# A change to a kernel

A Trainium2 kernel in raw Bass. Each change is traced through the code before it is run; then its result is given, and at the end why.

## The inputs

From the reference program:

~~~python
kernel_name = 'mk_prb_d1_jaxref_r8_17d16a'
~~~

The reference program's inputs, by name, type and shape:

~~~text
L0_attn_hidden_states: float32 [2, 2048, 256]
L0_attn_slope_rate: float32 [16, 1, 1]
L0_attn_w_qkv: float32 [6144, 256]
L0_attn_w_gate: float32 [2048, 256]
L0_attn_w_out: float32 [256, 2048]
L0_attn_norm_w: float32 [2048]
L0_ffn_router_w: float32 [256, 64]
L0_ffn_router_bias: float32 [64]
L0_ffn_wg: float32 [64, 256, 64]
L0_ffn_wu: float32 [64, 256, 64]
L0_ffn_wd: float32 [64, 64, 256]
L0_ffn_swg: float32 [2, 256, 256]
L0_ffn_swu: float32 [2, 256, 256]
L0_ffn_swd: float32 [2, 256, 256]
~~~

## The kernel

This version passes the check below. Parts that the changes do not touch are left out, as marked.

~~~python
from contextlib import ExitStack
import concourse.bass as bass
from concourse import mybir
F32 = mybir.dt.float32
F32R = mybir.dt.float32r
BF16 = mybir.dt.bfloat16
I32 = mybir.dt.int32
U32 = mybir.dt.uint32
ALU = mybir.AluOpType
ACT = mybir.ActivationFunctionType
AX = mybir.AxisListType
P = 128
B, N, D = 2, 2048, 256
T = B * N
KD = D // P
NH, HD = 16, 128
SB = 512
NSB = T // SB
CH = SB // P
SB_PER_SEQ = N // SB
NT = T // P
E, F, TOPK = 64, 64, 4
SLOT_TILES = T * TOPK // P + E
S, HS = 2, 256
FT = S * HS // P
LN_EPS = 1e-5
RMS_EPS = 1e-6
NSTEP = NH * NSB
SW = 2 * KD * 512 + FT * D
PLAIN, GATHER = 2, 8
RA, RB = 8, 8
RMS_PARTS = ((0, 8), (8, 28), (28, 32))
RING = 3
assert PLAIN == 2
NPAIR = SLOT_TILES // 2
assert NPAIR == 2 * (GATHER - PLAIN) * NSB and NT == CH * (NH - GATHER)
WE = KD * 2 * F
assert 2 * F == P
SHARED_COLS = (slice(0, 2 * KD * 512), slice(2 * KD * 512, SW))
RMS_BANK = (0, 5, 0)
TURN = ((6, 7), (1, 2))
GU = ((4, 5), (0, 1))
LINKS = 9
WC = KD * 4 * P
TAB = 2 * P + 2
def lightning_moe(nc, x, slope, wqkv, wgate, wout, norm_w, router_w, router_bias,
                  wexp, wdown, swg, swu, swd, out):
    xn_dram = nc.dram_tensor("xn_rows", [T, D], F32, kind="Internal").ap()
    slot_x = nc.dram_tensor("slot_x", [SLOT_TILES * P, D], F32, kind="Internal").ap()
    slot_y = nc.dram_tensor("slot_y", [SLOT_TILES * P, D], F32, kind="Internal").ap()
    tab_dram = nc.dram_tensor("decay_tables", [NH, P, TAB], F32, kind="Internal").ap()
    part = nc.dram_tensor("part", [T, D], F32, kind="Internal").ap()
    part2 = nc.dram_tensor("part2", [T, D], F32, kind="Internal").ap()
    top = ExitStack()
    with top:
        def sem(name):
            return top.enter_context(nc.semaphore(name))
        def sb_in(stack):
            return lambda name, shape, dt=F32: stack.enter_context(nc.sbuf_tensor(name, shape, dt))
        bank = [top.enter_context(nc.psum_tensor(f"bank{i}", [P, 512], F32)) for i in range(8)]
# ... lines 61 to 104 left out
        res_a = keep("res_a", [P, RA, D])
        with ExitStack() as st:
            sb = sb_in(st)
            sraw = sb("sraw", [P, SW])
# ... lines 109 to 158 left out
        kT = keep("kT", [P, SB])
        kv = keep("kv", [P, CH, 2 * HD])
        qT = keep("qT", [P, SB])
        tg = keep("tg", [P, SB])
        kp = keep("kp", [P, SB])
        sm = keep("sm", [P, SB])
        qp = keep("qp", [P, SB])
        state = keep("state", [P, CH, HD])
        o2 = keep("o2", [P, SB])
        og = keep("og", [P, SB])
# ... lines 169 to 229 left out
        wh_ready = sem("wh_ready")
        w_ready = sem("w_ready")
        zeroed = sem("zeroed")
        k_mm = sem("k_mm")
# ... lines 234 to 252 left out
        sm_ready = sem("sm_ready")
        state_step = sem("state_step")
        state_zero = sem("state_zero")
        acc_added = sem("acc_added")
        og_ready = sem("og_ready")
# ... lines 258 to 295 left out
        def at(ap, i):
            rest = " ".join("abc"[1:len(ap.shape) - 1])
            return ap[bass.ds(i, 1)].rearrange(f"o a {rest} -> (o a) {rest}")
        def at_col(tensor, i):
            return tensor[:, bass.ds(i, 1), :].rearrange("p o n -> p (o n)")
        def chunks(ap):
            return ap.rearrange("p (c m) -> p c m", c=CH)
        def per_chunk(ap):
            return ap.unsqueeze(1).to_broadcast([P, CH, ap.shape[-1]])
        def heads(eng, first_pair, last_pair, head):
            with eng.Fori(first_pair, last_pair) as hp:
                for par in range(2):
                    head(2 * hp + par, par)
        def first_phase_stored(eng):
            eng.wait_ge(part_stored, 16 * NSB)
            eng.wait_ge(xn_stored, 16 * NSB)
            eng.wait_ge(slots_zero, 16 * NSB)
            eng.wait_ge(tab_stored, 16)
        def last_rows(t, n):
            return res_a[:, t:t + n, :] if t < RA else res_b[:, t - RA:t - RA + n, :]
        block = top.enter_context(nc.Block())
        @block.sync
        def _(sp):
# ... lines 319 to 331 left out
            def store_rows(g):
                sp.wait_ge(xn_ready, CH * (g + 1))
                sp.dma_start(xn_grp[g], xn[:]).then_inc(xn_stored, 16)
            def group(g):
                if g < NSB - 1:
                    store_rows(g + 1)
                sp.wait_ge(part_ready, CH * (g + 1))
                if g < NSB - RING:
                    sp.dma_start(xin[g % RING][:], x_grp[g + RING]).then_inc(x_loaded[g % RING], 16)
                sp.dma_start(part_grp[g], res4[:]).then_inc(part_stored, 16)
# ... lines 342 to 346 left out
            def load_head(h):
                w = raw[:, 0:WC].rearrange("p (k n) -> p k n", k=KD)
                sp.dma_start(w[:, :, 0:3 * HD], at(wqkv, h)).then_inc(raw_loaded, 16)
                sp.dma_start(w[:, :, 3 * HD:4 * HD], at(wgate, h)).then_inc(raw_loaded, 16)
                sp.dma_start(raw[:, WC:WC + D], at(wout, h)).then_inc(raw_loaded, 16)
                sp.dma_start(raw[:, WC + D:WC + D + 1], at(norm_w, h)).then_inc(raw_loaded, 16)
                sp.dma_start(raw[:, WC + D + 1:], at(tab_dram, h)).then_inc(raw_loaded, 16)
            def next_head(h):
                sp.wait_ge(w_ready, h + 1)
                load_head((h + 1) % NH)
            sp.wait_ge(tab_stored, 16)
            load_head(0)
            for g in range(NSB - 2, NSB):
                group(g)
            def load_rows_to_scatter(first, last):
                with sp.Fori(first, last) as q:
                    for r in range(CH):
                        sp.wait_ge(scattered[r], 16 * TOPK * q)
                        sp.dma_start(xs[r // 2][:, r % 2, :], at(xn_tile, q * CH + r)).then_inc(row_loaded[r], 16)
# ... lines 366 to 371 left out
            def load_rows(q, r):
                sp.dma_start(xs[r][:], at(slot_x_pair, q)).then_inc(pair_loaded[r], 16)
            def load_experts(q, r):
                for j in range(2):
                    e = sp.value_load(etab[0:1, bass.ds(q * 2 + j, 1)], min_val=0, max_val=E - 1)
                    sp.dma_start(we[r][:, j, :], at(wexp, e)).then_inc(pair_loaded[r], 16)
                    sp.dma_start(wd[r][j * F:(j + 1) * F, :], at(wdown, e)).then_inc(pair_loaded[r], 16)
            def expert_step(m, more):
                for r in range(2):
                    q = 2 * m + r
                    sp.wait_ge(y_mm, q + 1)
                    if more:
                        load_rows(q + 2, r)
                        load_experts(q + 2, r)
                    sp.wait_ge(ys_ready, q + 1)
                    sp.dma_start(at(slot_y_pair, q), ys[r][:]).then_inc(y_stored[r], 16)
# ... lines 388 to 394 left out
            def expert_head(h, par):
                with sp.Fori(0, NSB) as b:
                    expert_step((h - PLAIN) * NSB + b, True)
                next_head(h + 1)
            heads(sp, PLAIN // 2, GATHER // 2 - 1, expert_head)
            expert_head(GATHER - 2, 0)
            m = (GATHER - 1 - PLAIN) * NSB
            with sp.Fori(0, NSB - 1) as b:
                expert_step(m + b, True)
            expert_step(m + NSB - 1, False)
            for r in range(2):
                sp.wait_ge(y_stored[r], 16 * NPAIR // 2)
            def gather_head(h, par):
                next_head(h)
                t0 = (h - GATHER) * CH
                for c2 in range(2):
                    for r in range(2):
                        sp.wait_ge(part2_stored[r], 16 * ((h - GATHER) * 2 + c2))
                        sp.dma_start(xr[r][:], at(part_tile, t0 + 2 * c2 + r)).then_inc(xr_loaded[r], 16)
                    for r in range(2):
                        sp.wait_ge(summed, TOPK * (t0 + 2 * c2 + r + 1))
                        sp.dma_start(at(part2_tile, t0 + 2 * c2 + r), xr[r][:]).then_inc(part2_stored[r], 16)
# ... lines 417 to 431 left out
        def _(pool):
# ... lines 433 to 446 left out
            def deviations(g):
                pool.wait_ge(var_ready, g + 1)
                pool.tensor_tensor(rs[:], ve[:], mhalf[:], ALU.pow).then_inc(rstd_ready, 1)
            def normalise(g):
                deviations(g)
                pool.wait_ge(rstd_ready, g + 1)
                pool.wait_ge(xn_stored, 16 * g)
                pool.wait_ge(xT_mm, g)
                pool.nop(nofuse=True)
                for c in range(CH):
                    pool.tensor_scalar(xn[:, c, :], xin[g % RING][:, c, :], mv[:, c, 0:1], rs[:, c:c + 1],
                                       ALU.subtract, ALU.mult).then_inc(xn_ready, 1)
            deviations(0)
            pool.wait_ge(tables, 2)
# ... lines 461 to 470 left out
            def scatter_row(q, r):
                pool.wait_ge(pos_ready, q + 1)
                pool.wait_ge(scattered[r], 16 * TOPK * q)
                pool.nop(nofuse=True)
                pool.tensor_copy(cur_pos[r][:], at_col(pos, q * CH + r)).then_inc(idx_copied, 1)
                pool.wait_ge(idx_copied, q * CH + r + 1)
                pool.wait_ge(row_loaded[r], 16 * (q + 1))
                pool.nop(nofuse=True)
                for k in range(TOPK):
                    pool.indirect_dma_start(out=slot_x, out_offset=bass.IndirectOffsetOnAxis(cur_pos[r][:, k:k + 1], 0),
                                            in_=xs[r // 2][:, r % 2, :], in_offset=None).then_inc(scattered[r], 16)
            with pool.Fori(0, NT // CH) as q:
                for r in range(CH):
                    scatter_row(q, r)
            for r in range(2):
                pool.wait_ge(y_stored[r], 16 * NPAIR // 2)
            with pool.Fori(0, NT // 2) as q:
                for r in range(2):
                    t = q * 2 + r
# ... lines 490 to 496 left out
                    for k in range(TOPK):
                        pool.indirect_dma_start(out=yk[r][:, k, :], out_offset=None, in_=slot_y,
                                                in_offset=bass.IndirectOffsetOnAxis(picked[r][:, k:k + 1], 0)).then_inc(gathered[r], 16)
            for j, (lo, hi) in enumerate(RMS_PARTS):
# ... lines 501 to 503 left out
        def _(act):
            def rows_T(g):
                act.wait_ge(xT_mm, g + 1)
                act.wait_ge(shl_ready, FT * g)
                act.nop(nofuse=True)
                for k in range(KD):
                    act.copy(xh[:, k, bass.ds(g * SB, SB)], bank[k][:]).then_inc(xh_ready, 1)
                for k in range(KD):
                    act.copy(xf[:, k, :], bank[k][:]).then_inc(xf_ready, 1)
# ... lines 513 to 516 left out
            def split_shared(i):
                part_cols = SHARED_COLS[i]
                act.wait_ge((sraw_loaded, sdown_loaded)[i], (64, 16)[i])
                act.copy(swh[:, part_cols], sraw[:, part_cols]).then_inc(swh_ready, 1)
# ... lines 521 to 526 left out
                def gate(ft):
                    act.wait_ge(sgu_mm, g * FT + ft + 1)
                    if ft == 0:
                        act.wait_ge(logits_mm, g + 1)
                    act.activation(ssg[ft % 2], bank[GU[ft % 2][0]][:], ACT.Silu).then_inc(ssg_ready, 1)
                def high(ft):
                    act.wait_ge(sh_ready, g * FT + ft + 1)
                    if ft == 0:
                        act.wait_ge(down_mm, 2 * g)
                    act.copy(shh[:, ft, :], sh[ft % 2]).then_inc(shh_ready, 1)
# ... lines 537 to 548 left out
            act.wait_ge(dve_const, 5)
            with act.Fori(0, NSB - 1) as g:
                group(g, True)
            def split_high_in(h, par):
                act.wait_ge(raw_loaded, 80 * (h + 1))
                act.copy(wh[par][:, 0:WC], raw[:, 0:WC]).then_inc(wh_ready, 1)
            def split_high_out(h, par):
                act.wait_ge(wos_ready, h + 1)
                act.copy(wh[par][:, WC:WC + D], wos[:]).then_inc(wh_ready, 1)
            def load_tokens(low, b):
                src = (xh, xl)[low][:, :, bass.ds(b * SB, SB)]
                act.copy(xc[low][:], src).then_inc(xc_ready, 1)
            def step(i, b_next, experts, next_weights=()):
                m = 2 * (i - PLAIN * NSB)
                def turned(r):
                    act.wait_ge(xsT_mm, m + r + 1)
                    act.copy(xsT[:].rearrange("p j k m -> p (j k m)"), bank[6][:]).then_inc(xsT_ready, 1)
                def silu_pair(r):
                    act.wait_ge(gu_mm, m + r + 1)
                    act.activation(sg[F:2 * F, :], bank[7][0:F, 0:2 * P], ACT.Silu).then_inc(sg_ready, 1)
                def result(r):
                    act.wait_ge(y_mm, m + r + 1)
                    act.wait_ge(y_stored[r], 8 * m)
                    for j in range(2):
                        ins = act.copy(ys[r][:, j, :], bank[6 + j][:, 0:D])
                    ins.then_inc(ys_ready, 1)
                if experts:
                    turned(0)
                act.wait_ge(k_mm, i + 1)
                act.activation(kv[:, 0:2, :].rearrange("p c n -> p (c n)"), bank[0][:], ACT.Silu).then_inc(k_silu, 1)
                act.wait_ge(v_mm, i + 1)
                act.activation(kv[:, 2:4, :].rearrange("p c n -> p (c n)"), bank[1][:], ACT.Silu).then_inc(v_silu, 1)
                if experts:
                    silu_pair(0)
                act.wait_ge(q_mm, i + 1)
                act.activation(qT[:], bank[2][:], ACT.Silu).then_inc(q_silu, 1)
                act.wait_ge(kT_mm, i + 1)
                act.copy(kT[:], bank[3][:]).then_inc(kT_ready, 1)
                if experts:
                    result(0)
                act.wait_ge(v_mm, i + 1)
                load_tokens(0, b_next)
                if experts:
                    turned(1)
                act.wait_ge(g_mm, i + 1)
                act.wait_ge(og_ready, i)
                act.activation(tg[:], bank[0][:], ACT.Tanh, scale=0.5).then_inc(tanh_done, 1)
                if experts:
                    silu_pair(1)
                load_tokens(1, b_next)
                if experts:
                    result(1)
                if next_weights:
                    first_phase_stored(act)
                    split_high_in(*next_weights)
                act.wait_ge(o_mm, i + 1)
                act.wait_ge(ssq_added, i)
                act.activation(o2[:], bank[5][:], ACT.Square).then_inc(o2_ready, 1)
                if next_weights:
                    split_high_out(*next_weights)
                act.wait_ge(og_ready, i + 1)
                act.copy(ogh[:], og[:]).then_inc(ogh_ready, 1)
# ... lines 611 to 618 left out
            act.activation(lc[:].rearrange("p t e -> p (t e)"), lc[:].rearrange("p t e -> p (t e)"), ACT.Exp).then_inc(pr_ready, 1)
            def head(experts):
                def run(h, par):
                    step(h * NSB, 1, experts, (h + 1, 1 - par))
                    with act.Fori(1, NSB - 1) as b:
                        step(h * NSB + b, b + 1, experts)
                    step(h * NSB + NSB - 1, 0, experts)
                return run
            for h in range(PLAIN):
                head(False)(h, h % 2)
# ... lines 629 to 633 left out
        def _(dve):
# ... lines 635 to 639 left out
            dve.wait_ge(pool_step, 7)
            dve.tensor_scalar(ns_all[:], slope_b[:], -1.0, None, ALU.mult).then_inc(route, 1)
            dve.tensor_scalar(dm0[:], dm[:], 0.0, None, ALU.max).then_inc(dve_const, 1)
            dve.wait_ge(route, 1)
            dve.tensor_tensor(karg[:], kcol[:], ns_all[:], ALU.mult).then_inc(dve_const, 1)
            NCONST = 1
            def decay_args(cols_, row):
                return dve.tensor_tensor(tab[:, :, cols_], row.unsqueeze(1).to_broadcast([P, NH, P]),
                                         ns_all[:].unsqueeze(2).to_broadcast([P, NH, P]), ALU.mult)
            decay_args(slice(P, 2 * P), mrow[:]).then_inc(dve_const, 1)
            def statistics(g, q, u):
                dve.wait_ge(x_loaded[u], 16 * (q + 1))
                dve.wait_ge(xn_ready, CH * g)
                for c in range(CH):
                    dve.bn_stats(stat[:, c, :], xin[u][:, c, :]).then_inc(stats_done, 1)
                dve.wait_ge(stats_done, CH * (g + 1))
                dve.nop(nofuse=True)
                for c in range(CH):
                    dve.bn_aggr(mv[:, c, :], stat[:, c, :]).then_inc(aggr_done, 1)
                dve.wait_ge(aggr_done, CH * (g + 1))
                dve.tensor_scalar(ve[:], mv[:, :, 1], LN_EPS, None, ALU.add).then_inc(var_ready, 1)
            def rows_low(g):
                dve.wait_ge(xf_ready, KD * (g + 1))
                dve.nop(nofuse=True)
                for k in range(KD):
                    dve.tensor_tensor(xl[:, k, bass.ds(g * SB, SB)], bank[k][:],
                                      xh[:, k, bass.ds(g * SB, SB)].bitcast(F32), ALU.subtract).then_inc(xl_ready, 1)
            def shared_rest(i):
                part_cols = SHARED_COLS[i]
                dve.wait_ge(swh_ready, i + 1)
                dve.tensor_tensor(swl[:, part_cols], sraw[:, part_cols], swh[:, part_cols].bitcast(F32), ALU.subtract).then_inc(swl_ready, 1)
# ... lines 671 to 673 left out
            for c in range(CH):
                dve.tensor_scalar(xn[:, c, :], xin[0][:, c, :], mv[:, c, 0:1], rs[:, c:c + 1],
                                  ALU.subtract, ALU.mult).then_inc(xn_ready, 1)
            shared_rest(0)
            dve.wait_ge(dve_const, 3)
# ... lines 679 to 683 left out
            def group(g, q, u, more):
                n = [0]
                def link(ins):
                    n[0] += 1
                    ins.then_inc(route, 1)
                    dve.wait_ge(route, NCONST + g * LINKS + n[0])
                def shared(ft):
                    j = g * FT + ft
                    dve.wait_ge(ssg_ready, j + 1)
                    if ft >= 2:
                        dve.wait_ge(shl_ready, j - 1)
                    dve.tensor_tensor(sh[ft % 2], ssg[ft % 2], bank[GU[ft % 2][1]][:], ALU.mult).then_inc(sh_ready, 1)
                def shared_low(ft):
                    j = g * FT + ft
                    dve.wait_ge(shh_ready, j + 1)
                    dve.tensor_tensor(shl[:, ft, :], sh[ft % 2], shh[:, ft, :].bitcast(F32), ALU.subtract).then_inc(shl_ready, 1)
# ... lines 700 to 702 left out
                dve.tensor_tensor(lc[:, bass.ds(g * CH, CH), :], lg, mx[:].unsqueeze(2).to_broadcast([P, CH, E]), ALU.subtract).then_inc(lc_ready, 1)
                link(dve.tensor_tensor(lgb[:], lg, per_chunk(rbias[:]), ALU.add))
                dve.nop(nofuse=True)
                for c in range(CH):
                    ins = dve.max(m8[:, c, :], lgb[:, c, :])
                    link(ins) if c == CH - 1 else None
                dve.nop(nofuse=True)
                for c in range(CH):
                    ins = dve.max_index(i8[:, c, :], m8[:, c, :], lgb[:, c, :])
                    link(ins) if c == CH - 1 else None
                idx = idxf[:, bass.ds(g * CH * TOPK, CH * TOPK)]
                link(dve.tensor_copy(idx.rearrange("p (c k) -> p c k", c=CH), i8[:, :, 0:TOPK]))
# ... lines 715 to 723 left out
                dve.nop(nofuse=True)
                with nc.allow_low_precision(reason="counts below 256 are exact"):
                    dve.tensor_reduce(mask[:], oh[:].rearrange("p (c k) e -> p c e k", k=TOPK), AX.X, ALU.add).then_inc(mask_ready, 1)
                shared_low(2)
                shared(3)
# ... lines 729 to 732 left out
                prod4 = prod[:].rearrange("p (c k) e -> p c k e", k=TOPK)
                link(dve.tensor_tensor(prod4, oh4, rk.unsqueeze(2).to_broadcast([P, CH, TOPK, E]), ALU.mult))
                dve.nop(nofuse=True)
                link(dve.tensor_reduce(rank[:, bass.ds(g * CH * TOPK, CH * TOPK)], prod[:], AX.X, ALU.add))
                link(dve.tensor_reduce(mgrp[:], mask[:].rearrange("p c e -> p e c"), AX.X, ALU.add))
                dve.tensor_tensor(macc[:], macc[:], mgrp[:], ALU.add).then_inc(macc_ready, 1)
                assert n[0] == LINKS, n
                if more:
                    rows_low(g + 1)
                dve.wait_ge(part_stored, 16 * g)
                for c in range(CH):
                    dve.wait_ge(down_mm, 2 * g + c // 2 + 1)
                    half = (c % 2) * D
                    dve.tensor_tensor(res4[:, c, :], xin[u][:, c, :], bank[6 + c // 2][:, half:half + D],
                                      ALU.add).then_inc(part_ready, 1)
            def scale_out(h):
                dve.wait_ge(raw_loaded, 80 * (h + 1))
                dve.tensor_scalar(wos[:], raw[:, WC:WC + D], raw[:, WC + D:WC + D + 1], 0.5,
                                  ALU.mult, ALU.mult).then_inc(wos_ready, 1)
            def split_low_in(h, par):
                dve.wait_ge(wh_ready, 2 * (h + 1))
                dve.tensor_tensor(wl[par][:, 0:WC], raw[:, 0:WC], wh[par][:, 0:WC].bitcast(F32), ALU.subtract)
            def split_low_out(h, par):
                dve.tensor_tensor(wl[par][:, WC:WC + D], wos[:], wh[par][:, WC:WC + D].bitcast(F32), ALU.subtract)
                dve.tensor_copy(hc[par][:], raw[:, WC + D + 1:]).then_inc(w_ready, 1)
            with dve.Fori(0, NSB // RING) as q:
                for u in range(RING):
                    group(q * RING + u, q, u, True)
# ... lines 761 to 766 left out
            def link(ins):
                done[0] += 1
                ins.then_inc(base_step, 1)
                dve.wait_ge(base_step, done[0])
            dve.wait_ge(tot_mm, 1)
            dve.tensor_scalar(tot_a[:], bank[3][:, CH * E:CH * E + E], float(P - 1), None, ALU.add).then_inc(counted, 1)
            dve.wait_ge(counted, 1)
            link(dve.tensor_single_scalar(tot_s[:], tot_a[:], P.bit_length() - 1, ALU.logical_shift_right))
            link(dve.tensor_copy(cnt[:], tot_s[:]))
            link(dve.tensor_tensor_scan(incl[:], cnt[:], zero_e[:], 0.0, ALU.add, ALU.add))
            link(dve.tensor_tensor(base[:], incl[:], cnt[:], ALU.subtract))
            link(dve.tensor_scalar(base2[:], base[:], float(P), None, ALU.mult))
            for j in range(2):
                link(dve.tensor_scalar(le[:, j, :], incl[:], tcol[:, j:j + 1], None, ALU.is_le))
            link(dve.tensor_reduce(ecol[:], le[:], AX.X, ALU.add))
            dve.tensor_scalar(ecl[:], ecol[:], float(E - 1), None, ALU.min).then_inc(ecl_ready, 1)
            def side(n, ins):
                ins.then_inc(side_step, 1)
                dve.wait_ge(side_step, n)
            def one_hot(n, b):
                idx = idxf[:, bass.ds(b * CH * TOPK, CH * TOPK)]
                side(n + 1, dve.tensor_tensor(oh[:], iota_e[:].unsqueeze(1).to_broadcast([P, CH * TOPK, E]),
                                              idx.unsqueeze(2).to_broadcast([P, CH * TOPK, E]), ALU.is_equal))
            def choose(n, values):
                side(n + 2, dve.tensor_tensor(prod[:].rearrange("p (c k) e -> p c k e", k=TOPK),
                                              oh[:].rearrange("p (c k) e -> p c k e", k=TOPK), values, ALU.mult))
            def place_first(b):
                one_hot(3 * b, b)
            def place_next(b):
                choose(3 * b, base2[:].unsqueeze(1).unsqueeze(1).to_broadcast([P, CH, TOPK, E]))
            def place_last(b):
                side(3 * b + 3, dve.tensor_reduce(posf[:], prod[:], AX.X, ALU.add))
                dve.nop(nofuse=True)
                dve.tensor_tensor(pos[:, bass.ds(b * CH, CH), :].rearrange("p t k -> p (t k)"), posf[:],
                                  rank[:, bass.ds(b * CH * TOPK, CH * TOPK)], ALU.add).then_inc(pos_ready, 1)
            def weigh_first(b):
                one_hot(3 * NSB + 4 * b, b)
            def weigh_next(b):
                choose(3 * NSB + 4 * b, lc[:, bass.ds(b * CH, CH), :].unsqueeze(2).to_broadcast([P, CH, TOPK, E]))
            def weigh_last(b):
                dve.nop(nofuse=True)
                side(3 * NSB + 4 * b + 3, dve.tensor_reduce(pk[:, bass.ds(b * CH, CH), :].rearrange("p c k -> p (c k)"), prod[:], AX.X, ALU.add))
                dve.nop(nofuse=True)
                side(3 * NSB + 4 * b + 4, dve.tensor_reduce(z[:, bass.ds(b * CH, CH)], lc[:, bass.ds(b * CH, CH), :], AX.X, ALU.add))
            def weights():
                n = 7 * NSB
                side(n + 1, dve.reciprocal(zi[:], z[:]))
                side(n + 2, dve.tensor_tensor(pz[:], pk[:], zi[:].unsqueeze(2).to_broadcast([P, NT, TOPK]), ALU.mult))
                side(n + 3, dve.tensor_reduce(ps4[:], pz[:], AX.X, ALU.add))
                side(n + 4, dve.reciprocal(pi4[:], ps4[:]))
                dve.tensor_tensor(wgt[:], pz[:], pi4[:].unsqueeze(2).to_broadcast([P, NT, TOPK]), ALU.mult).then_inc(wgt_ready, 1)
            def add_out(i, b_prev, start=False):
                if start:
                    first_phase_stored(dve)
                for k in range(KD):
                    dve.wait_ge(out_mm, KD * i + k + 1)
                    dve.wait_ge(acc_added, KD * i + k)
                    a = acc[:, k, bass.ds(b_prev * SB, SB)]
                    if start:
                        dve.tensor_copy(a, bank[3 + k][:]).then_inc(acc_added, 1)
                    else:
                        dve.tensor_tensor(a, a, bank[3 + k][:], ALU.add).then_inc(acc_added, 1)
            def step(i, b, b_prev, par, experts, zero_count=None, beside=(), next_weights=(), next_out=None, start=False):
                m = 2 * (i - PLAIN * NSB)
                dkT = per_chunk(hc[par][:, 0:P])
                qd = per_chunk(hc[par][:, P:2 * P])
                kd, bd = hc[par][:, 2 * P:2 * P + 1], hc[par][:, 2 * P + 1:2 * P + 2]
                def gated(r):
                    dve.wait_ge(sg_ready, m + r + 1)
                    for j in range(2):
                        dve.tensor_tensor(hT[j * F:(j + 1) * F, :], sg[F:2 * F, j * P:(j + 1) * P],
                                          bank[7][F:2 * F, j * P:(j + 1) * P], ALU.mult).then_inc(hT_ready, 1)
                if beside:
                    beside[0](b)
                if zero_count is not None:
                    dve.wait_ge(state_step, 4 * i)
                    dve.memset(state[:, 0, :], 0.0).then_inc(state_zero, 1)
                if experts:
                    gated(0)
                if zero_count is not None:
                    dve.wait_ge(state_zero, zero_count)
                dve.wait_ge(q_silu, i + 1)
                dve.tensor_tensor(chunks(qp[:]), chunks(qT[:]), qd, ALU.mult).then_inc(qp_ready, 1)
                dve.wait_ge(v_silu, i + 1)
                dve.tensor_scalar(chunks(kp[:]), kv[:, :, 0:HD], kd, None, ALU.mult).then_inc(kp_ready, 1)
                if beside:
                    beside[1](b)
                if next_weights:
                    split_low_in(*next_weights)
                if next_out is not None:
                    scale_out(next_out)
                dve.wait_ge(s_mm, i + 1)
                dve.tensor_tensor(chunks(sm[:]), chunks(bank[1][:]), dkT, ALU.mult).then_inc(sm_ready, 1)
                if experts:
                    gated(1)
                dve.wait_ge(kv_mm, i + 1)
                for c in range(CH - 1):
                    dve.wait_ge(state_step, 4 * i + c)
                    dve.scalar_tensor_tensor(state[:, c + 1, :], state[:, c, :], bd, chunks(bank[2][:])[:, c, :],
                                             ALU.mult, ALU.add).then_inc(state_step, 1)
                add_out(i, b_prev, start)
                if beside:
                    beside[2](b)
                if next_weights:
                    split_low_out(*next_weights)
                dve.wait_ge(o_mm, i + 1)
                dve.wait_ge(state_step, 4 * i + CH - 1)
                dve.scalar_tensor_tensor(state[:, 0, :], state[:, CH - 1, :], bd, chunks(bank[2][:])[:, CH - 1, :],
                                         ALU.mult, ALU.add).then_inc(state_step, 1)
                dve.wait_ge(tanh_done, i + 1)
                dve.wait_ge(o2_ready, i + 1)
                dve.scalar_tensor_tensor(og[:], tg[:], 1.0, bank[5][:], ALU.add, ALU.mult).then_inc(og_ready, 1)
                dve.wait_ge(ssq_added, i)
                q = ssq[:, bass.ds(b * SB, SB)]
                if start:
                    dve.tensor_copy(q, o2[:]).then_inc(ssq_added, 1)
                else:
                    dve.tensor_tensor(q, q, o2[:], ALU.add).then_inc(ssq_added, 1)
                dve.wait_ge(ogh_ready, i + 1)
                dve.tensor_tensor(ogl[:], og[:], ogh[:].bitcast(F32), ALU.subtract).then_inc(ogl_ready, 1)
            def combine(t, n, r):
                dve.wait_ge(summed, TOPK * t)
                dve.nop(nofuse=True)
                dve.tensor_copy(cols[:], at_col(wgt, t)).then_inc(cols_ready, 1)
                dve.wait_ge(cols_ready, t + 1)
                dve.wait_ge(xr_loaded[r], 16 * (n + 1))
                dve.wait_ge(gathered[r], 16 * TOPK * (n + 1))
                for k in range(TOPK):
                    dve.wait_ge(summed, TOPK * t + k)
                    dve.scalar_tensor_tensor(xr[r][:], yk[r][:, k, :], cols[:, k:k + 1], xr[r][:],
                                             ALU.mult, ALU.add).then_inc(summed, 1)
            def head(experts, gather, beside=(), start=False):
                def run(h, par):
                    t0 = (h - GATHER) * CH
                    n0 = (h - GATHER) * 2
                    step(h * NSB, 0, NSB - 1, par, experts, 2 * h + 1, beside, (), h + 1, start)
                    for b in range(1, SB_PER_SEQ) if gather else ():
                        combine(t0 + b - 1, n0 + (b - 1) // 2, (b - 1) % 2)
                        step(h * NSB + b, b, b - 1, par, experts)
                    if not gather:
                        with dve.Fori(1, SB_PER_SEQ) as b:
                            step(h * NSB + b, b, b - 1, par, experts, None, beside, (), None, start)
                    b = SB_PER_SEQ
                    if gather:
                        combine(t0 + CH - 1, n0 + 1, 1)
                    step(h * NSB + b, b, b - 1, par, experts, 2 * h + 2, beside, (h + 1, 1 - par), None, start)
                    with dve.Fori(SB_PER_SEQ + 1, NSB) as b:
                        step(h * NSB + b, b, b - 1, par, experts, None, beside, (), None, start)
                return run
            dve.wait_ge(k_mm, 1)
            head(False, False, (place_first, place_next, place_last), True)(0, 0)
            dve.wait_ge(etab_mm, 1)
            dve.tensor_copy(etab[:], bank[6][0:1, 0:2 * P]).then_inc(routed, 1)
            dve.wait_ge(pr_ready, 1)
            head(False, False, (weigh_first, weigh_next, weigh_last))(1, 1)
            weights()
            dve.wait_ge(wgt_ready, 1)
            heads(dve, PLAIN // 2, GATHER // 2, head(True, False))
            heads(dve, GATHER // 2, NH // 2, head(False, True))
            def mean_squares(j):
                lo, hi = RMS_PARTS[j]
                dve.wait_ge(rms_mm, j + 1)
                dve.tensor_scalar(rmsv[:, lo:hi], bank[RMS_BANK[j]][:, lo:hi], 1.0 / (NH * HD), RMS_EPS,
                                  ALU.mult, ALU.add).then_inc(rmsv_ready, 1)
            mean_squares(0)
            mean_squares(1)
            for b in range(NSB):
                if b == 1:
                    add_out(NSTEP, NSB - 1)
                    mean_squares(2)
                dve.wait_ge(accT_mm, b + 1)
                for c in range(CH):
                    t = b * CH + c
                    for j, (lo, hi) in enumerate(RMS_PARTS):
                        if t == lo:
                            dve.wait_ge(rms_ready, j + 1)
                    if t == 0:
                        dve.wait_ge(res_loaded, 16)
                    elif t >= RA and (t - RA) % RB == 0:
                        dve.wait_ge(more_loaded[(t - RA) // RB], 16)
                    o = last_rows(t, 1).rearrange("p o d -> p (o d)")
                    src = bank[TURN[b % 2][c // 2]][:, (c % 2) * D:(c % 2 + 1) * D]
                    dve.scalar_tensor_tensor(o, src, rms[:, t:t + 1], o, ALU.mult, ALU.add).then_inc(final, 1)
        @block.tensor
        def _(pe):
            def rows_T(g):
                pe.wait_ge(xn_ready, CH * (g + 1))
                pe.wait_ge(xl_ready, KD * g)
                pe.wait_ge(sh_ready, FT * g)
                for k in range(KD):
                    for c in range(CH):
                        mm = pe.transpose(bank[k][:, c * P:(c + 1) * P], xn[:, c, k * P:(k + 1) * P], ident[:])
                mm.then_inc(xT_mm, 1)
# ... lines 960 to 963 left out
            def group(g, more):
# ... lines 965 to 998 left out
                def down(c, fts):
                    dst = bank[6 + c // 2][:, (c % 2) * D:(c % 2 + 1) * D]
                    for ft in fts:
                        c0 = 2 * KD * 512 + ft * D
                        rh, rl = swh[:, c0:c0 + D], swl[:, c0:c0 + D]
                        lh, ll = shh[:, ft, c * P:(c + 1) * P], shl[:, ft, c * P:(c + 1) * P]
                        pe.matmul(dst, lh, rh, start=(ft == 0), stop=False)
                        pe.matmul(dst, lh, rl, start=False, stop=False)
                        mm = pe.matmul(dst, ll, rh, start=False, stop=(ft == FT - 1))
                    return mm
                pe.wait_ge(swl_ready, 2)
                pe.wait_ge(part_ready, CH * g)
# ... lines 1011 to 1016 left out
                for c in range(0, CH, 2):
                    down(c, range(FT - 1, FT))
                    down(c + 1, range(FT)).then_inc(down_mm, 1)
            with pe.Fori(0, NSB - 1) as g:
                group(g, True)
            group(NSB - 1, False)
            pe.wait_ge(macc_ready, NSB + 1)
            pe.matmul(bank[3][:, CH * E:CH * E + E], ones_bf[:], macc[:], start=True, stop=True).then_inc(tot_mm, 1)
            def project(dst, par, which, b):
                for k in range(KD):
                    cols_ = slice((k * 4 + which) * P, (k * 4 + which + 1) * P)
                    tok = bass.ds(b * SB, SB)
                    lh, ll = wh[par][:, cols_], wl[par][:, cols_]
                    rh, rl = xh[:, k, tok], xl[:, k, tok]
                    pe.matmul(dst, lh, rh, start=(k == 0), stop=False)
                    pe.matmul(dst, lh, rl, start=False, stop=False)
                    mm = pe.matmul(dst, ll, rh, start=False, stop=(k == KD - 1))
                return mm
            def project_kv(half, par):
                for c in range(2 * half, 2 * half + 2):
                    dst = bank[half][:, (c % 2) * 2 * HD:(c % 2 + 1) * 2 * HD]
                    for k in range(KD):
                        cols_ = slice((k * 4 + 1) * P, (k * 4 + 3) * P)
                        lh, ll = (xc[i][:, k, c * P:(c + 1) * P] for i in range(2))
                        rh, rl = wh[par][:, cols_], wl[par][:, cols_]
                        pe.matmul(dst, lh, rh, start=(k == 0), stop=False)
                        pe.matmul(dst, lh, rl, start=False, stop=False)
                        mm = pe.matmul(dst, ll, rh, start=False, stop=(k == KD - 1))
                return mm
            def project_out(i, par):
                pe.wait_ge(ogl_ready, i)
                pe.wait_ge(zeroed, 2)
                for f in range(KD):
                    cols_ = slice(WC + f * P, WC + (f + 1) * P)
                    lh, ll = wh[par][:, cols_], wl[par][:, cols_]
                    dst = bank[3 + f][:]
                    pe.matmul(dst, lh, ogh[:], start=True, stop=False)
                    pe.matmul(dst, lh, ogl[:], start=False, stop=False)
                    pe.matmul(dst, ll, ogh[:], start=False, stop=True).then_inc(out_mm, 1)
            def step(i, b, par, par_prev, experts):
                ch = [slice(c * P, (c + 1) * P) for c in range(CH)]
                m = 2 * (i - PLAIN * NSB)
                def turn(r):
                    pe.wait_ge(pair_loaded[r], 40 * m + 80)
                    pe.wait_ge(ys_ready, m + r)
                    for j in range(2):
                        for k in range(KD):
                            o = (j * KD + k) * P
                            mm = pe.transpose(bank[6][:, o:o + P], xs[r][:, j, k * P:(k + 1) * P], ident[:])
                    mm.then_inc(xsT_mm, 1)
                def gate_up(r):
                    pe.wait_ge(xsT_ready, m + r + 1)
                    for j in range(2):
                        for k in range(KD):
                            mm = pe.matmul(bank[7][:, j * P:(j + 1) * P], we[r][:, j, k * P:(k + 1) * P],
                                           xsT[:, j, k, :], start=(k == 0), stop=(k == KD - 1))
                    mm.then_inc(gu_mm, 1)
                def down(r):
                    pe.wait_ge(hT_ready, 2 * (m + r + 1))
                    for j in range(2):
                        ps = slice(j * F, (j + 1) * F)
                        mm = pe.matmul(bank[6 + j][:, 0:D], hT[ps, :], wd[r][ps, :], start=True, stop=True)
                    mm.then_inc(y_mm, 1)
                pe.wait_ge(xc_ready, 2 * i + 2)
                pe.wait_ge(tanh_done, i)
                project_kv(0, par).then_inc(k_mm, 1)
                if experts:
                    turn(0)
                pe.wait_ge(sm_ready, i)
                project_kv(1, par).then_inc(v_mm, 1)
                if experts:
                    gate_up(0)
                pe.wait_ge(state_step, 4 * i)
                project(bank[2][:], par, 0, b).then_inc(q_mm, 1)
                pe.wait_ge(k_silu, i + 1)
                pe.wait_ge(counted, 1)
                pe.wait_ge(acc_added, KD * i)
                for c in range(CH):
                    if c == CH // 2:
                        pe.wait_ge(v_silu, i + 1)
                    mm = pe.transpose(bank[3][:, ch[c]], kv[:, c, 0:HD], ident[:])
                mm.then_inc(kT_mm, 1)
                if experts:
                    down(0)
                project(bank[0][:], par, 3, b).then_inc(g_mm, 1)
                if experts:
                    turn(1)
                pe.wait_ge(q_silu, i + 1)
                pe.wait_ge(kT_ready, i + 1)
                for c in range(CH):
                    mm = pe.matmul(bank[1][:, ch[c]], kT[:, ch[c]], qT[:, ch[c]], start=True, stop=True)
                mm.then_inc(s_mm, 1)
                if experts:
                    gate_up(1)
                pe.wait_ge(kp_ready, i + 1)
                for c in range(CH):
                    mm = pe.matmul(bank[2][:, ch[c]], kp[:, ch[c]], kv[:, c, HD:2 * HD], start=True, stop=True)
                mm.then_inc(kv_mm, 1)
                project_out(i, par_prev)
                if experts:
                    down(1)
                pe.wait_ge(sm_ready, i + 1)
                pe.wait_ge(qp_ready, i + 1)
                pe.wait_ge(og_ready, i)
                for c in range(CH):
                    pe.wait_ge(state_step, 4 * i + c)
                    pe.matmul(bank[5][:, ch[c]], kv[:, c, HD:2 * HD], sm[:, ch[c]], start=True, stop=False)
                    mm = pe.matmul(bank[5][:, ch[c]], state[:, c, :], qp[:, ch[c]], start=False, stop=True)
                mm.then_inc(o_mm, 1)
            def head(experts):
                def run(h, par):
                    pe.wait_ge(w_ready, h + 1)
                    step(h * NSB, 0, par, 1 - par, experts)
                    with pe.Fori(1, NSB) as b:
                        step(h * NSB + b, b, par, par, experts)
                return run
            pe.wait_ge(w_ready, 1)
            step(0, 0, 0, 0, False)
            with pe.Fori(1, NSB) as b:
                step(b, b, 0, 0, False)
            pe.wait_ge(ecl_ready, 1)
            for j in range(2):
                mm = pe.matmul(bank[6][0:1, j * P:(j + 1) * P], ecl[:, j:j + 1], ident[:], start=True, stop=True)
            mm.then_inc(etab_mm, 1)
            for h in range(1, PLAIN):
                head(False)(h, h % 2)
            heads(pe, PLAIN // 2, GATHER // 2, head(True))
            heads(pe, GATHER // 2, NH // 2, head(False))
            def squares(j):
                for t in range(*RMS_PARTS[j]):
                    mm = pe.matmul(bank[RMS_BANK[j]][:, t:t + 1], ssq[:, t * P:(t + 1) * P], ones[:], start=True, stop=True)
                mm.then_inc(rms_mm, 1)
            def turn_back(b):
                if b >= 2:
                    pe.wait_ge(final, CH * (b - 1))
                for c in range(CH):
                    t = b * CH + c
                    for k in range(KD):
                        o = (c % 2) * D + k * P
                        mm = pe.transpose(bank[TURN[b % 2][c // 2]][:, o:o + P], acc[:, k, t * P:(t + 1) * P], ident[:])
                mm.then_inc(accT_mm, 1)
            pe.wait_ge(ssq_added, NSTEP - 1)
            pe.wait_ge(acc_added, KD * NSTEP)
            pe.wait_ge(tanh_done, NSTEP)
            squares(0)
            turn_back(0)
            pe.wait_ge(og_ready, NSTEP)
            squares(1)
            pe.wait_ge(sm_ready, NSTEP)
            pe.wait_ge(state_step, 4 * NSTEP)
            turn_back(1)
            project_out(NSTEP, 1)
# ... lines 1169 to 1175 left out
def kernel(**inputs):
    import numpy as np
    import concourse.bacc as bacc
    from concourse.bass_utils import run_bass_kernel_spmd as run
    a = {k: np.asarray(v) for k, v in inputs.items()}
    feats = a["L0_attn_w_qkv"].reshape(NH, 3, HD, KD, P)
    gates = a["L0_attn_w_gate"].reshape(NH, HD, KD, P)
    wg = a["L0_ffn_wg"].reshape(E, KD, P, F)
    wu = a["L0_ffn_wu"].reshape(E, KD, P, F)
    arrays = {
        "x_rows": a["L0_attn_hidden_states"].reshape(T, D),
        "slope_row": a["L0_attn_slope_rate"].reshape(NH),
        "wqkv_in": feats.transpose(0, 4, 3, 1, 2).reshape(NH, P, KD, 3 * HD),
        "wgate_in": gates.transpose(0, 3, 2, 1),
        "wout_in": a["L0_attn_w_out"].reshape(D, NH, HD).transpose(1, 2, 0),
        "norm_in": a["L0_attn_norm_w"].reshape(NH, HD, 1),
        "router_in": a["L0_ffn_router_w"],
        "bias_in": a["L0_ffn_router_bias"],
# ... lines 1194 to 1201 left out
    args = [nc.dram_tensor(k, v.shape, mybir.dt.from_np(v.dtype), kind="ExternalInput").ap() for k, v in arrays.items()]
    args.append(nc.dram_tensor("out_rows", (T, D), F32, kind="ExternalOutput").ap())
    lightning_moe(nc, *args)
    r = run(nc, [arrays], core_ids=[0])
    return r.results[0]["out_rows"].reshape(B, N, D)
~~~

## The check

Each version is built for the chip and then run in the instruction-level simulator with its race detector on. The run must end, and the outputs must be finite and agree with the reference within bounds. A version can fail by a data race, a semaphore race, a deadlock, NaN or inf, wrong values, a read of memory that it has not written, or a refusal by the build. The simulator fills memory that was never written with NaN and refuses most reads of bytes that still belong to an earlier tile.

## Change 1, to the kernel above

~~~diff
--- before.py
+++ after.py
@@ -826,7 +826,7 @@
                         dve.tensor_copy(a, bank[3 + k][:]).then_inc(acc_added, 1)
                     else:
                         dve.tensor_tensor(a, a, bank[3 + k][:], ALU.add).then_inc(acc_added, 1)
-            def step(i, b, b_prev, par, experts, zero_count=None, beside=(), next_weights=(), next_out=None, start=False):
+            def step(i, b, b_prev, par, experts, last=False, beside=(), next_weights=(), next_out=None, start=False):
                 m = 2 * (i - PLAIN * NSB)
                 dkT = per_chunk(hc[par][:, 0:P])
                 qd = per_chunk(hc[par][:, P:2 * P])
@@ -838,13 +838,6 @@
                                           bank[7][F:2 * F, j * P:(j + 1) * P], ALU.mult).then_inc(hT_ready, 1)
                 if beside:
                     beside[0](b)
-                if zero_count is not None:
-                    dve.wait_ge(state_step, 4 * i)
-                    dve.memset(state[:, 0, :], 0.0).then_inc(state_zero, 1)
-                if experts:
-                    gated(0)
-                if zero_count is not None:
-                    dve.wait_ge(state_zero, zero_count)
                 dve.wait_ge(q_silu, i + 1)
                 dve.tensor_tensor(chunks(qp[:]), chunks(qT[:]), qd, ALU.mult).then_inc(qp_ready, 1)
                 dve.wait_ge(v_silu, i + 1)
@@ -871,8 +864,11 @@
                     split_low_out(*next_weights)
                 dve.wait_ge(o_mm, i + 1)
                 dve.wait_ge(state_step, 4 * i + CH - 1)
-                dve.scalar_tensor_tensor(state[:, 0, :], state[:, CH - 1, :], bd, chunks(bank[2][:])[:, CH - 1, :],
-                                         ALU.mult, ALU.add).then_inc(state_step, 1)
+                if last:
+                    dve.memset(state[:, 0, :], 0.0).then_inc(state_step, 1)
+                else:
+                    dve.scalar_tensor_tensor(state[:, 0, :], state[:, CH - 1, :], bd, chunks(bank[2][:])[:, CH - 1, :],
+                                             ALU.mult, ALU.add).then_inc(state_step, 1)
                 dve.wait_ge(tanh_done, i + 1)
                 dve.wait_ge(o2_ready, i + 1)
                 dve.scalar_tensor_tensor(og[:], tg[:], 1.0, bank[5][:], ALU.add, ALU.mult).then_inc(og_ready, 1)
@@ -899,21 +895,27 @@
                 def run(h, par):
                     t0 = (h - GATHER) * CH
                     n0 = (h - GATHER) * 2
-                    step(h * NSB, 0, NSB - 1, par, experts, 2 * h + 1, beside, (), h + 1, start)
+                    step(h * NSB, 0, NSB - 1, par, experts, False, beside, (), h + 1, start)
                     for b in range(1, SB_PER_SEQ) if gather else ():
                         combine(t0 + b - 1, n0 + (b - 1) // 2, (b - 1) % 2)
-                        step(h * NSB + b, b, b - 1, par, experts)
+                        step(h * NSB + b, b, b - 1, par, experts, b == SB_PER_SEQ - 1)
                     if not gather:
-                        with dve.Fori(1, SB_PER_SEQ) as b:
-                            step(h * NSB + b, b, b - 1, par, experts, None, beside, (), None, start)
+                        with dve.Fori(1, SB_PER_SEQ - 1) as b:
+                            step(h * NSB + b, b, b - 1, par, experts, False, beside, (), None, start)
+                        b = SB_PER_SEQ - 1
+                        step(h * NSB + b, b, b - 1, par, experts, True, beside, (), None, start)
                     b = SB_PER_SEQ
                     if gather:
                         combine(t0 + CH - 1, n0 + 1, 1)
-                    step(h * NSB + b, b, b - 1, par, experts, 2 * h + 2, beside, (h + 1, 1 - par), None, start)
-                    with dve.Fori(SB_PER_SEQ + 1, NSB) as b:
-                        step(h * NSB + b, b, b - 1, par, experts, None, beside, (), None, start)
+                    step(h * NSB + b, b, b - 1, par, experts, False, beside, (h + 1, 1 - par), None, start)
+                    with dve.Fori(SB_PER_SEQ + 1, NSB - 1) as b:
+                        step(h * NSB + b, b, b - 1, par, experts, False, beside, (), None, start)
+                    b = NSB - 1
+                    step(h * NSB + b, b, b - 1, par, experts, True, beside, (), None, start)
                 return run
             dve.wait_ge(k_mm, 1)
+            dve.memset(state[:, 0, :], 0.0).then_inc(state_zero, 1)
+            dve.wait_ge(state_zero, 1)
             head(False, False, (place_first, place_next, place_last), True)(0, 0)
             dve.wait_ge(etab_mm, 1)
             dve.tensor_copy(etab[:], bank[6][0:1, 0:2 * P]).then_inc(routed, 1)
@@ -1053,7 +1055,7 @@
                     pe.matmul(dst, lh, ogh[:], start=True, stop=False)
                     pe.matmul(dst, lh, ogl[:], start=False, stop=False)
                     pe.matmul(dst, ll, ogh[:], start=False, stop=True).then_inc(out_mm, 1)
-            def step(i, b, par, par_prev, experts):
+            def step(i, b, par, par_prev, experts, first=False, last=False):
                 ch = [slice(c * P, (c + 1) * P) for c in range(CH)]
                 m = 2 * (i - PLAIN * NSB)
                 def turn(r):
@@ -1109,7 +1111,7 @@
                 if experts:
                     gate_up(1)
                 pe.wait_ge(kp_ready, i + 1)
-                for c in range(CH):
+                for c in range(CH - 1 if last else CH):
                     mm = pe.matmul(bank[2][:, ch[c]], kp[:, ch[c]], kv[:, c, HD:2 * HD], start=True, stop=True)
                 mm.then_inc(kv_mm, 1)
                 project_out(i, par_prev)
@@ -1120,20 +1122,21 @@
                 pe.wait_ge(og_ready, i)
                 for c in range(CH):
                     pe.wait_ge(state_step, 4 * i + c)
-                    pe.matmul(bank[5][:, ch[c]], kv[:, c, HD:2 * HD], sm[:, ch[c]], start=True, stop=False)
-                    mm = pe.matmul(bank[5][:, ch[c]], state[:, c, :], qp[:, ch[c]], start=False, stop=True)
+                    empty = first and c == 0
+                    mm = pe.matmul(bank[5][:, ch[c]], kv[:, c, HD:2 * HD], sm[:, ch[c]], start=True, stop=empty)
+                    if not empty:
+                        mm = pe.matmul(bank[5][:, ch[c]], state[:, c, :], qp[:, ch[c]], start=False, stop=True)
                 mm.then_inc(o_mm, 1)
+            def steps(h, par, par_prev, experts):
+                pe.wait_ge(w_ready, h + 1)
+                for b0 in range(0, NSB, SB_PER_SEQ):
+                    step(h * NSB + b0, b0, par, par if b0 else par_prev, experts, first=True)
+                    with pe.Fori(b0 + 1, b0 + SB_PER_SEQ - 1) as b:
+                        step(h * NSB + b, b, par, par, experts)
+                    step(h * NSB + b0 + SB_PER_SEQ - 1, b0 + SB_PER_SEQ - 1, par, par, experts, last=True)
             def head(experts):
-                def run(h, par):
-                    pe.wait_ge(w_ready, h + 1)
-                    step(h * NSB, 0, par, 1 - par, experts)
-                    with pe.Fori(1, NSB) as b:
-                        step(h * NSB + b, b, par, par, experts)
-                return run
-            pe.wait_ge(w_ready, 1)
-            step(0, 0, 0, 0, False)
-            with pe.Fori(1, NSB) as b:
-                step(b, b, 0, 0, False)
+                return lambda h, par: steps(h, par, 1 - par, experts)
+            steps(0, 0, 0, False)
             pe.wait_ge(ecl_ready, 1)
             for j in range(2):
                 mm = pe.matmul(bank[6][0:1, j * P:(j + 1) * P], ecl[:, j:j + 1], ident[:], start=True, stop=True)
~~~

### Trace

1. The diff in order.
   - DVE `step` signature: `zero_count` becomes `last`.
   - DVE `step` body: seven lines leave. They hold the wait `state_step >= 4*i`, the memset of `state[:, 0, :]`, `if experts: gated(0)`, and the wait on `state_zero`.
   - DVE `step` end: with `last`, a memset of `state[:, 0, :]` replaces the update from bank 2 and still increments `state_step`.
   - DVE `head`: the loops are split so that b = 3 and b = 7 pass `last=True`. One memset with `state_zero` goes before head 0.
   - PE `step`: gains `first` and `last`. `last` drops the fourth kv matmul into bank 2. `first` drops the state matmul of chunk 0 into bank 5.
   - PE `steps`: new driver with `Fori` pieces; head 0 now uses it too.

2. Loop coverage. NSB = 4096/512 = 8 and SB_PER_SEQ = 2048/512 = 4. `Fori` excludes its upper bound, since `Fori(0, NSB)` makes the eight expert steps of a head.
   - DVE without gather: 0; 1, 2; 3 (last); 4; 5, 6; 7 (last).
   - DVE with gather: 0; 1, 2, 3 with last at 3; then 4; 5, 6; 7 (last).
   - PE: 0 (first); 1, 2; 3 (last); 4 (first); 5, 6; 7 (last).
   The two engines agree on which steps are last, and each makes eight steps a head.

3. Does `state_step` still count 4 per step? A normal step gives 3 from the chunk loop and 1 from the closing update. A last step gives 3 and 1 from the memset. For i = 3 the value goes 12, 13, 14, 15, 16, so PE waits of `4*i + c` and of `4*i` keep their meaning.

4. Does the new memset overwrite a `state[:, 0, :]` that is still being read? PE reads chunk 0 in step i for `bank[5]`, and `dve.wait_ge(o_mm, i + 1)` precedes the memset. DVE's own read of chunk 0 made `state_step` 4i+1, and `dve.wait_ge(state_step, 4 * i + CH - 1)` asks for 4i+3. Both readers are finished.

5. Who orders the memset before the next reads? In step i+1 the DVE update of chunk 1 waits `state_step >= 4*(i+1)`, which the memset's increment completes. For i = 0 the new `dve.memset(...).then_inc(state_zero, 1)` is followed by `dve.wait_ge(state_zero, 1)`. That memset sits behind `k_mm >= 1`, as the old one did. Zero is therefore seen by its only remaining reader at a sequence start.

6. Bank 2 with `last`: PE writes chunks 0 to 2. DVE's `range(CH - 1)` reads exactly chunks 0, 1 and 2, and the read of chunk 3 is on the branch not taken. PE's next `project(bank[2][:], ...)` waits `state_step >= 4*(i+1)`, past all three reads. `mm` is bound in the shorter loop, so `kv_mm` still gets 1.

7. Bank 5 with `first`: chunk 0 gets one matmul with `start=True, stop=True`. The columns are a distinct 128 per chunk, and each chunk opens and closes its own pair before the next chunk begins. By the Trainium skill's page on PSUM, `first_mm` clears bits, not data, so chunk 0's finished numbers survive the starts of chunks 1 to 3. State zero contributes nothing, so the values match.

8. Waits that left with the removed block: `state_step >= 4*i` and `state_zero >= zero_count`. The former protected only the moved memset, which now stands behind the pair in step 4; the latter protected the read covered in step 5.

9. The removed block also contained `if experts: gated(0)`. Is it placed anywhere else? In the new DVE `step` the text runs `beside[0](b)`, then directly `dve.wait_ge(q_silu, i + 1)`. Later only `if experts: gated(1)` remains, after the `sm` product. No added line calls `gated(0)`. `gated(r)` is the writer of `hT` and each call raises `hT_ready` by 2.

10. Who needs it? PE's `down(r)` does `pe.wait_ge(hT_ready, 2 * (m + r + 1))`. The first expert step is h = 2, i = 16, and m = 2*(16 - 16) = 0. PE reaches `down(0)` after `kT_mm` and waits for `hT_ready >= 2`. Heads 0 and 1 have `experts` False, so nothing raised it: its value is 0.

11. Can `gated(1)` supply the 2? DVE at i = 16 does `qp`, `kp` and `scale_out`, then `dve.wait_ge(s_mm, 17)` before `sm` and before `gated(1)`. PE issues the `s_mm` matmuls only after `down(0)`, `project(bank[0][:], ...)` and `turn(1)` in its program order. So `s_mm` stays at 16 while PE sits at `down(0)`.
    - PE waits for DVE's `hT_ready`.
    - DVE waits for PE's `s_mm`.
    ACT cannot break this: after `kT_ready` it stands in `result(0)` on `y_mm >= 1`, which `down(0)` would raise. SP in `expert_step(0, True)` also waits `y_mm >= 1`. Even apart from this, `gated(1)` would wait `sg_ready >= 2`, which needs `gate_up(1)`, also behind `down(0)`.

12. Does anything fail before head 2? Heads 0 and 1 use the altered state code only, checked in steps 2 to 8. `steps(0, 0, 0, False)` waits `w_ready >= 1` and passes par_prev 0, as the old head 0 did. The `beside` helpers get integers at b = 3 and 7; their counts such as `3 * b + 3` follow b, so `side_step` advances by 3 for place and 4 for weigh as formerly. Memset of an SBUF slice on DVE is a legal operand.

13. Weighing. The reworked state reset holds together. The lost call starves `hT_ready` at i = 16 on every schedule, closing a PE and DVE cycle before any stale `hT` could be read, so the missing product would not get as far as wrong values. The forecast is a hang in the first expert head.

Verdict before the run: it deadlocks (chance of passing: 2 in 100).

### Result

The version deadlocked.

~~~text
DeadlockException: Deadlock detected!
simulate(): machine quiescent with 26 timeline(s) still parked — deadlock:
  Core 0: PE waits for DVE, DVE waits for PE.
  The program has branches, so an instruction said to be still to come may never run.
  Core 0: PE is stuck at I-7159 (Matmult, kernel.py:1080): hT_ready (Sem195) is 0 and must be >= 2. DVE I-3777 (TensorTensor, kernel.py:837) wou
~~~

## Trying a fix

Steps 9 to 11 found it: `down(0)` at kernel.py:1080 waits for `hT_ready` 2 with m = 0, and the count is 0 because `gated(0)` left with the memset block. The message is cut inside its DVE line, kernel.py:837. The call has to return ahead of `s_mm`; its old place before `q_silu` serves.

~~~diff
--- before.py
+++ after.py
@@ -839,4 +839,6 @@
                 if beside:
                     beside[0](b)
+                if experts:
+                    gated(0)
                 dve.wait_ge(q_silu, i + 1)
                 dve.tensor_tensor(chunks(qp[:]), chunks(qT[:]), qd, ALU.mult).then_inc(qp_ready, 1)
~~~

With `gated(0)` back in its old place, each expert step raises `hT_ready` by 4 again, the first 2 before DVE waits for `s_mm`, so `down(0)` can go on. The remaining risk is the reworked reset, which the hang hid in heads 2 to 15: the race detector may still want an order around the closing memset or chunk 0. Counts of `state_step` stay 4 a step, and the waits on `o_mm` and `state_step` cover both readers, so a pass is likely. Chance of passing: 88 in 100.

The patched version passed the check.

The pass confirms that `gated(0)` was the missing writer and that the reworked state reset runs clean with it; the patched version was not run on a chip. The patch cures the fault. It restores the call's former place between `beside[0](b)` and the `q_silu` wait, adds no order that the kernel lacked before the change, and gives up no part of the state change. The code shows no other place to mend.

## Why change 1 failed

A semaphore wait whose only remaining increments lie behind that same wait never ends. Here PE's program order puts `s_mm` behind `down(0)`, and DVE's puts `gated(1)` behind its wait for `s_mm`. The rule comes from the code and the message. Before the change, `gated(0)` stood ahead of the `q_silu` wait and waited for `sg_ready`, which ACT raises in `silu_pair(0)` from the result of `gate_up(0)`; PE issues `gate_up(0)` before `down(0)`. A chip would hang too (not run): the Trainium skill's page on debugging hangs lists unsatisfiable semaphore waits.

The trace in hindsight. The forecast of a hang in the first expert head was right. Steps 9 to 11 decide it, and they hold against the code.

Recounted: eight steps a head, `state_step` rising by 4 a step, i = 16, m = 0 and 2 per `gated` call all hold.

The patched version's pass, with the rest of the change kept, settles for the simulator the questions of steps 2 to 8 and 12: the memset's order, the three-matmul kv step and the skipped state matmul. It settles nothing about the chip. Steps 9 to 11 rest on printed lines.

To carry over. When a block is removed, list every statement inside it, including unrelated calls interleaved between its write and its wait, and for each semaphore those calls raise, check that its remaining increments still reach every count waited for, and that none of the needed ones depends on the wait that it must satisfy.
